# A change to a kernel

A Trainium2 kernel in raw Bass. Each change is traced through the code before it is run; then its result is given, and at the end why.

## The inputs

From the reference program:

~~~python
kernel_name = 'mk_adj_ffn_d1_adj_r2_3ca6a2'
_drawn_inputs = setup_inputs
def setup_inputs(seed: int=0):
    np.random.seed(seed)
    _w = jnp.asarray
    def _rec_inputs():
        import jax
        import jax.numpy as jnp
        _gk = jax.random.key(seed)
        x = -0.0002928 + 1 * jax.random.normal(jax.random.fold_in(_gk, 1), (128, 128, 128), jnp.float32)
        _a = jax.random.bernoulli(jax.random.fold_in(_gk, 2), 0.125, (128, 128))
        adj = _a.astype(jnp.int32)
        return (x, adj)
    x, adj = _rec_inputs()
    def _L0_gnn_setup():
        import jax, jax.numpy as jnp
        import numpy as np
        LEAKY_ALPHA = 0.2
        key = jax.random.key(seed)
        k1, k2, k3, k4 = jax.random.split(key, 4)
        B, N, Fin, Fout = (8, 1024, 128, 128)
        h = jax.random.normal(k1, (B, N, Fin), dtype=jnp.float32)
        adj = jax.random.randint(k2, (N, N), 0, 2, dtype=jnp.int32)
        W = jax.random.normal(k3, (Fin, Fout), dtype=jnp.float32) * (1.414 * (6.0 / (Fin + Fout)) ** 0.5)
        a = jax.random.normal(k4, (2 * Fout, 1), dtype=jnp.float32) * (1.414 * (6.0 / (2 * Fout + 1)) ** 0.5)
        return {'h': h, 'adj': adj, 'W': W, 'a': a}
    _L0_gnn_all = _L0_gnn_setup()
    _L0_gnn_in = {k: v for k, v in _L0_gnn_all.items() if k in ('W', 'a')}
    del _L0_gnn_all
    def _L0_ffn_setup():
        import jax, jax.numpy as jnp
        import numpy as np
        TOP_K = 2
        LN_EPS = 1e-05
        key = jax.random.key(seed)
        ks = jax.random.split(key, 8)
        B, S, D, E, H = (16, 512, 128, 8, 512)
        x = jax.random.normal(ks[0], (B, S, D), dtype=jnp.float32)
        Wr = jax.random.normal(ks[1], (D, E), dtype=jnp.float32) * 0.1
        br = jnp.zeros((E,), dtype=jnp.float32)
        ln_g = jnp.ones((E, D), dtype=jnp.float32)
        ln_b = jnp.zeros((E, D), dtype=jnp.float32)
        W1 = jax.random.normal(ks[2], (E, D, H), dtype=jnp.float32) * (1.0 / np.sqrt(D))
        b1 = jnp.zeros((E, H), dtype=jnp.float32)
        W2 = jax.random.normal(ks[3], (E, H, D), dtype=jnp.float32) * (1.0 / np.sqrt(H))
        b2 = jnp.zeros((E, D), dtype=jnp.float32)
        return {'x': x, 'Wr': Wr, 'br': br, 'ln_g': ln_g, 'ln_b': ln_b, 'W1': W1, 'b1': b1, 'W2': W2, 'b2': b2}
    _L0_ffn_all = _L0_ffn_setup()
    _L0_ffn_in = {k: v for k, v in _L0_ffn_all.items() if k in ('Wr', 'br', 'ln_g', 'ln_b', 'W1', 'b1', 'W2', 'b2')}
    del _L0_ffn_all
    return {'x': x, 'adj': adj, 'L0_gnn_W': _L0_gnn_in['W'], 'L0_gnn_a': _L0_gnn_in['a'], 'L0_ffn_Wr': _L0_ffn_in['Wr'], 'L0_ffn_br': _L0_ffn_in['br'], 'L0_ffn_ln_g': _L0_ffn_in['ln_g'], 'L0_ffn_ln_b': _L0_ffn_in['ln_b'], 'L0_ffn_W1': _L0_ffn_in['W1'], 'L0_ffn_b1': _L0_ffn_in['b1'], 'L0_ffn_W2': _L0_ffn_in['W2'], 'L0_ffn_b2': _L0_ffn_in['b2']}
def setup_inputs(seed=0):
    import zlib
    import numpy as np
    out = dict(_drawn_inputs(seed))
    spreads = {'L0_ffn_br': (0.0, 0.1),
     'L0_ffn_ln_g': (1.0, 0.2),
     'L0_ffn_ln_b': (0.0, 0.286),
     'L0_ffn_b1': (0.0, 0.288),
     'L0_ffn_b2': (0.0, 0.1)}
    factors = {}
    for name, (base, spread) in spreads.items():
        noise = np.random.default_rng([zlib.crc32(name.encode()), seed]).standard_normal(out[name].shape)
        drawn = base * np.exp(spread * noise) if base else spread * noise
        out[name] = jnp.asarray(drawn.astype(out[name].dtype))
    for name, factor in factors.items():
        out[name] = (out[name] * factor).astype(out[name].dtype)
    return out
~~~

## The kernel

This version passes the check below. Parts that the changes do not touch are left out, as marked.

~~~python
import concourse.bass as bass
from concourse import mybir
from contextlib import ExitStack
F32 = mybir.dt.float32
F16 = mybir.dt.float16
BF16 = mybir.dt.bfloat16
I32 = mybir.dt.int32
ALU = mybir.AluOpType
ACT = mybir.ActivationFunctionType
AXX = mybir.AxisListType.X
B, N, D = 128, 128, 128
E, H = 8, 512
HC = H // 128
GB = 4
NG = B // GB
CB = 8
BLK = 4 * GB
PAIRS = 2 * B * N
TP = 512
TC = TP // 128
NT = PAIRS // TP + E
RB, YB = 4, 2
CAP = B * N + TP
META = 4
ROW = D + META
EPS = 1e-5
ROUTE = 20
SLOPE = 0.2
GUESS = float(0x5f3759df)
NEG = -1e30
WS = 64.0
def program(nc, x, adj, W, a, Wr, br, ln_g, ln_b, W1, b1, W2, b2, out):
    ctx = ExitStack()
    with ctx:
        def sb(name, shape, dt=F32):
            return ctx.enter_context(nc.sbuf_tensor(name, shape, dt))
        def sem(name):
            return ctx.enter_context(nc.semaphore(name))
        rows_d = nc.dram_tensor("rows_d", [E * CAP + TP, ROW], I32).ap()
        y_d = nc.dram_tensor("y_d", [PAIRS, D], F32).ap()
        ps = ctx.enter_context(nc.psum_tensor("ps", [128, 8, 512], F32))
        def bank(n):
            return ps[:, n, :].rearrange("p (b d) -> p b d", b=GB)
# ... lines 44 to 46 left out
        ident = sb("ident", [128, 128])
        ident16 = sb("ident16", [128, 128], F16)
        ones_b = sb("ones_b", [128, 128], BF16)
        tri_b = sb("tri_b", [128, 128], BF16)
        ones2 = sb("ones2", [2, 128], F16)
        rev = sb("rev", [128, E])
        ecap = sb("ecap", [128, E])
        ids = sb("ids", [128, B], I32)
        pad = sb("pad", [128, ROW], I32)
        tile_no = sb("tile_no", [128, NT])
        iota_i = sb("iota_i", [128, 2 * E + NT], I32)
        zero8 = sb("zero8", [128, E])
        adj_i = sb("adj_i", [128, 128], I32)
        mask_bias = sb("mask_bias", [128, 128])
        mask_b = sb("mask_b", [128, 128], BF16)
# ... lines 62 to 74 left out
        w_stage = sb("w_stage", [128, 2, H])
        w1h = sb("w1h", [128, E * H], F16)
        w1l = sb("w1l", [128, E * H], F16)
        w2h = sb("w2h", [128, E * H], F16)
        w2l = sb("w2l", [128, E * H], F16)
        b1c = sb("b1c", [128, E * HC])
        b2_f = sb("b2_f", [1, E * D])
        b2_h = sb("b2_h", [1, E * D], F16)
        b2_l = sb("b2_l", [1, E * D], F16)
        b2_hl = sb("b2_hl", [2, E * D], F16)
        arena = sb("arena", [128, 10 * 2 * GB * 128])
        h, hT, wh, e_sc, p, pT, hp, ex, xn, xnT = (
            arena[:, n * 2 * GB * 128:(n + 1) * 2 * GB * 128].rearrange("p (a b d) -> p a b d", a=2, b=GB)
            for n in range(10))
# ... lines 89 to 97 left out
        veps = sb("veps", [128, 2, 3 * GB])
        half_bits = sb("half_bits", [128, 3 * GB], I32)
        guess = sb("guess", [128, 3 * GB])
        root = sb("root", [128, 3 * GB])
# ... lines 102 to 107 left out
        lg = sb("lg", [128, BLK, E])
        lg2 = sb("lg2", [128, BLK, E])
        eq = sb("eq", [128, BLK, E])
        top1 = sb("top1", [128, BLK])
        top2 = sb("top2", [128, BLK])
        pick = sb("pick", [128, 2, BLK])
        oh1 = sb("oh1", [128, BLK, E])
        oh2 = sb("oh2", [128, BLK, E])
        both = sb("both", [128, BLK, E], BF16)
        blk_sum = sb("blk_sum", [128, E])
        seen = sb("seen", [128, E])
        seen_b = sb("seen_b", [128, E], BF16)
        gap = sb("gap", [128, BLK])
        egap = sb("egap", [128, BLK])
        den = sb("den", [128, BLK])
        rk = sb("rk", [128, BLK, E])
        pos = sb("pos", [128, 2, BLK])
        meta = sb("meta", [128, BLK, META])
        row_out = sb("row_out", [128, 4, GB, ROW], I32)
        idx = sb("idx", [128, 2, 2 * GB], I32)
        til_i = sb("til_i", [128, E], I32)
        til = sb("til", [128, E])
        t0 = sb("t0", [128, E + 1])
        jump = sb("jump", [128, E])
        past = sb("past", [128, NT])
        rf = sb("rf", [128, NT])
        ef = sb("ef", [128, NT])
        code = sb("code", [128, NT])
        tabs = sb("tabs", [1, 2 * NT + E], I32)
        row_in = sb("row_in", [128, RB, TC, ROW], I32)
        rT = sb("rT", [128, 2, 2 * TP], F16)
        yw = sb("yw", [128, YB, TC, D])
        is_first = sb("is_first", [128, TC])
        w_sel = sb("w_sel", [128, RB, TC])
        y_idx = sb("y_idx", [128, RB, TC], I32)
        s_const = sem("s_const")
        s_w_rows = sem("s_w_rows")
# ... lines 145 to 191 left out
        s_vq = sem("s_vq")
        s_scales = sem("s_scales")
        s_xn = sem("s_xn")
        s_xn_hi = sem("s_xn_hi")
        s_xn_lo = sem("s_xn_lo")
        s_xT_ps = sem("s_xT_ps")
        s_xT = sem("s_xT")
        s_l_ps = sem("s_l_ps")
        s_l = sem("s_l")
        s_route = sem("s_route")
        s_gap = sem("s_gap")
        s_egap = sem("s_egap")
        s_both = sem("s_both")
        s_seen = sem("s_seen")
        s_rank_ps = sem("s_rank_ps")
        s_rows = sem("s_rows")
        s_cnt_ps = sem("s_cnt_ps")
        s_tab_chain = sem("s_tab_chain")
        s_tab = sem("s_tab")
        s_pads = sem("s_pads")
        s_rT_ps = sem("s_rT_ps")
        s_rT = sem("s_rT")
        s_up_ps = sem("s_up_ps")
        s_gelu = sem("s_gelu")
        s_hid_hi = sem("s_hid_hi")
        s_hid_lo = sem("s_hid_lo")
        s_down_ps = sem("s_down_ps")
        s_yw = sem("s_yw")
        s_c_half = sem("s_c_half")
        s_c_sum = sem("s_c_sum")
        s_stored = sem("s_stored")
        s_scat = [sem(f"s_scat{n}") for n in range(2)]
        s_rows_in = [sem(f"s_rows_in{n}") for n in range(RB)]
        s_y_out = [sem(f"s_y_out{n}") for n in range(YB)]
        s_y_in = [sem(f"s_y_in{n}") for n in range(2)]
        def since(n, first):
            return not isinstance(n, int) or n >= first
        class Chain:
            def __init__(self, eng, sem, base, steps):
                self.eng, self.sem, self.base, self.steps, self.n = eng, sem, base, steps, 0
            def __call__(self, ins):
                self.step(ins)
                self.wait()
            def step(self, ins):
                self.n += 1
                ins.then_inc(self.sem, 1)
            def wait(self):
                self.eng.wait_ge(self.sem, self.base + self.n)
            def end(self):
                assert self.n == self.steps, self.n
        def group(g):
            return not isinstance(g, int) or 0 <= g < NG
        def of(g, b=None):
            return bass.ds(g * GB, GB) if b is None else bass.ds(g * GB + b, 1)
        def x1_of(g, b):
            return x1[:, of(g, b), :].rearrange("p a d -> p (a d)")
        LOOP_A = 8
        TURNS_A = (NG - 4 - LOOP_A) // 4
        def phase_a(eng, slot):
            for s in range(-4, LOOP_A):
                slot(s, s % 4, (s - 5) // 4)
            with eng.Fori(0, TURNS_A) as i:
                for k in range(4):
                    slot(i * 4 + (LOOP_A + k), (LOOP_A + k) % 4, i + (LOOP_A - 4) // 4)
            for s in range(LOOP_A + 4 * TURNS_A, NG + 5):
                slot(s, s % 4, (s - 5) // 4)
        def routes(s, k):
            return k == 1 and not (isinstance(s, int) and s < 5)
        FIRST_B = RB
        TURNS_B = (NT - FIRST_B - 2) // RB
        def phase_b(eng, slot):
            for s in range(-2, FIRST_B):
                slot(s, s % RB)
            with eng.Fori(0, TURNS_B) as i:
                for k in range(RB):
                    slot(i * RB + (FIRST_B + k), k)
            for s in range(FIRST_B + RB * TURNS_B, NT):
                slot(s, s % RB)
        def tile(t):
            return not isinstance(t, int) or 0 <= t < NT
        def ps_rT(q):
            return ps[:, q, :].bitcast(F16)
        ps_up = ps[:, 2:6, :]
        def ps_y(q):
            return ps[:, 6 + q, :].rearrange("p (s d) -> p s d", s=TC)
        def hid(q):
            return arena[:, q * HC * TP:(q + 1) * HC * TP].rearrange("p (c t) -> p c t", c=HC)
        def part_of(n):
            first = 2 * HC * TP + n * HC * TP // 2
            return arena[:, first:first + HC * TP // 2].bitcast(F16).rearrange("p (c t) -> p c t", c=HC)
        def hid_h(q):
            return part_of(2 * q)
        def hid_l(q):
            return part_of(2 * q + 1)
        def y_in(q):
            return (w1h, w1l)[q][:, :].bitcast(F32).rearrange("p (b d) -> p b d", b=CB)
        block = ctx.enter_context(nc.Block())
        @block.sync
        def _(sp):
            xv = x.rearrange("b n d -> n b d")
            def load_x(i):
                if since(i, 1):
                    sp.wait_ge(s_x_in, i * 16)
                v = bass.ds(i * CB, CB)
                sp.dma_start(x1[:, v, :], xv[:, v, :]).then_inc(s_x_in, 16)
            load_x(0)
            load_x(1)
            for dst, src in [(adj_i[:, :], adj), (w_gnn[:, :], W), (wr[:, :], Wr),
# ... lines 300 to 303 left out
                             (b2_f[:, :], b2.rearrange("(o e) d -> o (e d)", o=1))]:
                sp.dma_start(dst, src).then_inc(s_w_rows, 16)
            for n in range(2 * E):
                if n >= 1:
                    sp.wait_ge(s_w_staged, 16 * n)
                if n >= 2:
                    sp.wait_ge(s_w_lo, n - 1)
                if n >= 2 and n % 2 == 0:
                    sp.wait_ge(s_b1_mm, n // 2)
                if n % 2 == 0:
                    src, dst = W1[n // 2], w_stage[:, 0, :]
                else:
                    src = W2[n // 2].rearrange("(c p) d -> p c d", p=128)
                    dst = w_stage[:, 1, :].rearrange("p (c d) -> p c d", c=HC)
                sp.dma_start(dst, src).then_inc(s_w_staged, 16)
                if n in (5, 9):
                    load_x(2 if n == 5 else 3)
            sp.wait_ge(s_b2_parts, 2)
            sp.dma_start(b2_hl[0:1, :], b2_h[:, :]).then_inc(s_b2_moved, 16)
            sp.dma_start(b2_hl[1:2, :], b2_l[:, :]).then_inc(s_b2_moved, 16)
            with sp.Fori(4, B // CB) as i:
                load_x(i)
            sp.wait_ge(s_tab, 1)
            for q in range(2):
                sp.wait_ge(s_scat[q], 128 * (NG // 2))
            no_pair = pad[:, :].rearrange("p (c r) -> p c r", c=1).to_broadcast([128, TP // 128, ROW])
            for e in range(E):
                n_e = sp.value_load(tabs[0:1, 2 * NT + e:2 * NT + e + 1], min_val=0, max_val=B * N)
                sp.dma_start(rows_d[bass.ds(n_e + e * CAP, TP), :].rearrange("(c p) r -> p c r", p=128),
                             no_pair).then_inc(s_pads, 16)
            sp.dma_start(rows_d[E * CAP:E * CAP + TP, :].rearrange("(c p) r -> p c r", p=128),
                         no_pair).then_inc(s_pads, 16)
            sp.wait_ge(s_pads, 16 * (E + 1))
            def load_rows(t, k):
                r = sp.value_load(tabs[0:1, bass.ds(t, 1)], min_val=0, max_val=E * CAP)
                sp.dma_start(row_in[:, k, :, :], rows_d[bass.ds(r, TP), :].rearrange("(c p) r -> p c r", p=128))\
                    .then_inc(s_rows_in[k], 16)
            for k in range(RB):
                load_rows(k, k)
            with sp.Fori(1, NT // RB) as i:
                for k in range(RB):
                    sp.wait_ge(s_sel, i * (3 * RB) + 3 * (k - RB + 1))
                    load_rows(i * RB + k, k)
            for q in range(YB):
                sp.wait_ge(s_y_out[q], 16 * TC * NT // YB)
            yv = y_d.rearrange("(b n k) d -> n b (k d)", n=N, k=2)
            ov = out.rearrange("b n d -> n b d")
            def load_y(c, q):
                sp.dma_start(y_in(q), yv[:, bass.ds(c * CB, CB), :]).then_inc(s_y_in[q], 16)
            def store(c):
                sp.wait_ge(s_c_sum, c + 1)
                v = bass.ds(c * CB, CB)
                sp.dma_start(ov[:, v, :], x1[:, v, :]).then_inc(s_stored, 16)
            for q in range(2):
                load_y(q, q)
            with sp.Fori(0, B // CB // 2 - 1) as i:
                for q in range(2):
                    store(i * 2 + q)
                    load_y(i * 2 + (2 + q), q)
            for q in range(2):
                store(B // CB - 2 + q)
            sp.wait_ge(s_stored, 16 * (B // CB))
        @block.gpsimd
        def _(pool):
            for t, v in ((ident, 0.0), (tri_b, 1.0), (ones_b, 1.0), (ones2, 1.0), (ones_row, 1.0),
                         (seen, 0.0), (zero8, 0.0)):
                pool.memset(t[:, :], v).then_inc(s_const, 1)
            pool.memset(pad[:, 0:D], 0).then_inc(s_const, 1)
            pool.memset(pad[:, D:D + 1].bitcast(F32), PAIRS + 1.0).then_inc(s_const, 1)
            pool.memset(pad[:, D + 1:ROW], 0).then_inc(s_const, 1)
            pool.iota(ids[:, :], pattern=[[2 * N, B]], base=1, channel_multiplier=2).then_inc(s_const, 1)
            pool.iota(iota_i[:, 0:E], pattern=[[-1, E]], base=E, channel_multiplier=0).then_inc(s_const, 1)
            pool.iota(iota_i[:, E:2 * E], pattern=[[CAP, E]], base=0, channel_multiplier=0).then_inc(s_const, 1)
            pool.iota(iota_i[:, 2 * E:], pattern=[[1, NT]], base=0, channel_multiplier=0).then_inc(s_const, 1)
            pool.wait_ge(s_const, 14)
            pool.affine_select(out=ident[:, :], in_=ident[:, :], compare_op=ALU.not_equal, fill=1.0, base=0,
                               pattern=[[-1, 128]], channel_multiplier=1).then_inc(s_const, 1)
            pool.affine_select(out=tri_b[:, :], in_=tri_b[:, :], compare_op=ALU.is_gt, fill=0.0, base=0,
                               pattern=[[1, 128]], channel_multiplier=-1).then_inc(s_const, 1)
            def slot(s, k, j):
                g, q = s - 5, (k - 5) % 2
                if group(g):
                    pool.wait_ge(s_rows, g + 1)
                    pool.nop(nofuse=True)
                    for n in range(2 * GB):
                        pool.indirect_dma_start(
                            rows_d[:, :], bass.IndirectOffsetOnAxis(ap=idx[:, q, n:n + 1], axis=0),
                            row_out[:, (k + 3) % 4, n % GB, :], None).then_inc(s_scat[q], 16)
            phase_a(pool, slot)
            def slot_b(s, k):
                if tile(s) and not (isinstance(s, int) and s < 0):
                    pool.wait_ge(s_yw, s + 1)
                    pool.nop(nofuse=True)
                    for c in range(TC):
                        pool.indirect_dma_start(
                            y_d[:, :],
                            bass.IndirectOffsetOnAxis(ap=y_idx[:, k, c:c + 1], axis=0),
                            yw[:, k % YB, c, :], None, bounds_check=PAIRS - 1,
                            oob_is_err=False).then_inc(s_y_out[k % YB], 16)
            phase_b(pool, slot_b)
        @block.scalar
        def _(act):
            def slot(s, k, j):
                if isinstance(s, int) and 0 <= s + 3 < E:
                    e = s + 3
                    act.wait_ge(s_cols, 2)
# ... lines 410 to 415 left out
                if group(g):
                    act.wait_ge(s_wh_ps, g + 1)
                    if since(g, 2):
                        act.wait_ge(s_att_ps, g - 1)
                    act.copy(wh[:, q, :, :], ps_wh).then_inc(s_wh, 1)
# ... lines 421 to 432 left out
                if group(g):
                    act.wait_ge(s_s_ps, g + 1)
                    if since(g, 2):
                        act.wait_ge(s_leaky, g - 1)
                    act.activation(e_sc[:, q, :, :], ps_s, ACT.Relu, scale=SLOPE - 1.0).then_inc(s_relu, 1)
# ... lines 438 to 457 left out
                if group(g):
                    act.wait_ge(s_scales, g + 1)
                    if since(g, 2):
                        act.wait_ge(s_xT_ps, g - 1)
                        act.wait_ge(s_xn_lo, g - 1)
                    act.nop(nofuse=True)
                    for b in range(GB):
                        last = act.activation(xn[:, q, b, :], x1_of(g, b), ACT.Identity, bias=nbias2[:, q, b:b + 1],
                                              scale=rtot[:, q, b:b + 1])
                    last.then_inc(s_xn, 1)
                g, q = s + 3, (k + 3) % 2
                if group(g):
# ... lines 470 to 481 left out
            def slot_b(s, k):
                t, q = s + 2, k % 2
                if tile(t):
                    act.wait_ge(s_rT_ps, t + 1)
                    if since(t, 2):
                        act.wait_ge(s_up_ps, 2 * t - 2)
                    act.copy(rT[:, q, :], ps_rT(q)).then_inc(s_rT, 1)
                t, q = s + 1, (k + 1) % 2
                if tile(t):
                    e = act.value_load(tabs[0:1, bass.ds(t + NT, 1)], min_val=0, max_val=E - 1)
                    if since(t, 2):
                        act.wait_ge(s_hid_lo, 2 * t - 2)
                    for half in range(2):
                        act.wait_ge(s_up_ps, 2 * t + (half + 1))
                        act.nop(nofuse=True)
                        for c in range(half * HC // 2, (half + 1) * HC // 2):
                            last = act.activation(hid(q)[:, c, :], ps_up[:, c, :], ACT.Gelu,
                                                  bias=b1c[:, bass.ds(e * HC + c, 1)], scale=1.0 / WS)
                        last.then_inc(s_gelu, 1)
                t, q = s, k % 2
                if tile(t):
                    act.wait_ge(s_down_ps, t + 1)
                    act.wait_ge(s_sel, 3 * t + 3)
                    r = k % YB
                    if since(t, YB):
                        act.wait_ge(s_y_out[r], (t - r) * (16 * TC // YB))
                    for c in range(TC):
                        last = act.activation(yw[:, r, c, :], ps_y(q)[:, c, :], ACT.Copy,
                                              scale=w_sel[:, k, c:c + 1])
                    last.then_inc(s_yw, 1)
            phase_b(act, slot_b)
        @block.vector
        def _(dve):
            def spread(ap, shape, dim):
                return ap.unsqueeze(dim).to_broadcast(shape)
            dve.wait_ge(s_const, 16)
# ... lines 518 to 529 left out
            dve.memset(veps[:, :, :], 1.0).then_inc(s_veps_set, 1)
            dve.tensor_scalar(b2_h[:, :], b2_f[:, :], WS, None, ALU.mult).then_inc(s_b2_parts, 1)
            dve.wait_ge(s_b2_parts, 1)
            dve.scalar_tensor_tensor(b2_l[:, :], b2_f[:, :], WS, b2_h[:, :], ALU.mult, ALU.subtract).then_inc(s_b2_parts, 1)
            dve.wait_ge(s_cols_T, 1)
            dve.tensor_copy(cols[:, 0:50], ps[:, 0, 0:50]).then_inc(s_cols, 1)
            dve.wait_ge(s_cols, 1)
            dve.tensor_scalar(g_ws[:, :], cols[:, 32:40], WS, None, ALU.mult).then_inc(s_cols, 1)
            dve.wait_ge(s_wT_T, 1)
            dve.tensor_copy(w_gnnT[:, :], ps[:, 1, 0:128]).then_inc(s_wT, 1)
# ... lines 540 to 545 left out
            def stats(g, q, st, s_stats):
                dve.nop(nofuse=True)
                for b in range(GB):
                    last = dve.bn_stats(st[:, q, b, :], x1_of(g, b))
                last.then_inc(s_stats, 1)
            def mean_variance(g, q, st, mv, s_stats, s_aggr):
                dve.wait_ge(s_stats, g + 1)
                dve.nop(nofuse=True)
                for b in range(GB):
                    last = dve.bn_aggr(mv[:, q, b, :], st[:, q, b, :])
                last.then_inc(s_aggr, 1)
            ALLE = [128, BLK, E]
            def picks(j, c):
                dve.wait_ge(s_l, j * 4 + 4)
                c(dve.tensor_tensor(lg[:, :, :], lg[:, :, :], spread(br_rep[:, :], ALLE, 1), ALU.add))
                for src, top, oh, n in ((lg, top1, oh1, 0), (lg2, top2, oh2, 1)):
                    c(dve.tensor_reduce(top[:, :], src[:, :, :], AXX, ALU.max))
                    c(dve.tensor_tensor(eq[:, :, :], src[:, :, :], spread(top[:, :], ALLE, 2), ALU.is_equal))
                    c(dve.tensor_tensor(eq[:, :, :], eq[:, :, :], spread(rev[:, :], ALLE, 1), ALU.mult))
                    c(dve.tensor_reduce(pick[:, n, :], eq[:, :, :], AXX, ALU.max))
                    c(dve.tensor_tensor(oh[:, :, :], spread(pick[:, n, :], ALLE, 2), spread(rev[:, :], ALLE, 1),
                                        ALU.is_equal))
                    if n == 0:
                        c(dve.scalar_tensor_tensor(lg2[:, :, :], oh1[:, :, :], -3e38, lg[:, :, :], ALU.mult, ALU.add))
                        dve.tensor_copy(seen_b[:, :], seen[:, :]).then_inc(s_seen, 1)
                dve.tensor_tensor(both[:, :, :], oh1[:, :, :], oh2[:, :, :], ALU.add).then_inc(s_both, 1)
                dve.tensor_tensor(gap[:, :], top2[:, :], top1[:, :], ALU.subtract).then_inc(s_gap, 1)
            def places(j, c, k, ids_of):
                dve.wait_ge(s_both, j + 1)
                c(dve.tensor_reduce(blk_sum[:, :], both[:, :, :].rearrange("p b e -> p e b"), AXX, ALU.add))
                dve.tensor_tensor(seen[:, :], seen[:, :], blk_sum[:, :], ALU.add)
                dve.wait_ge(s_egap, j + 1)
                c(dve.tensor_scalar(den[:, :], egap[:, :], 1.0, None, ALU.add))
                c(dve.reciprocal(den[:, :], den[:, :]))
                c(dve.tensor_scalar(den[:, :], den[:, :], 1.0 / WS, None, ALU.mult))
                c(dve.tensor_tensor(meta[:, :, 3], den[:, :], egap[:, :], ALU.mult))
                dve.tensor_tensor(meta[:, :, 2], den[:, :], meta[:, :, 3], ALU.subtract)
                dve.tensor_copy(meta[:, :, 1], pick[:, 0, :])
                dve.tensor_copy(meta[:, :, 0], ids[:, ids_of])
                dve.wait_ge(s_rank_ps, j + 1)
                c(dve.tensor_tensor(rk[:, :, :], ps_r, spread(ecap[:, :], ALLE, 1), ALU.add))
                dve.tensor_tensor(eq[:, :, :], rk[:, :, :], oh1[:, :, :], ALU.mult)
                c(dve.tensor_tensor(lg2[:, :, :], rk[:, :, :], oh2[:, :, :], ALU.mult))
                dve.tensor_reduce(pos[:, 0, :], eq[:, :, :], AXX, ALU.add)
                c(dve.tensor_reduce(pos[:, 1, :], lg2[:, :, :], AXX, ALU.add))
            def rows(g, q, k):
                if since(g, 2):
                    dve.wait_ge(s_scat[q], (g - q) * 64)
                dve.wait_ge(s_xn_lo, g + 1)
                dve.tensor_copy(row_out[:, k, :, D:ROW].bitcast(F32), meta[:, k * GB:(k + 1) * GB, :])
                dve.tensor_copy(idx[:, q, :].rearrange("p (n b) -> p n b", n=2),
                                pos[:, :, k * GB:(k + 1) * GB]).then_inc(s_rows, 1)
            def slot(s, k, j):
                if isinstance(s, int) and 0 <= s + 3 < E:
                    e = s + 3
                    v = slice(e * H, (e + 1) * H)
                    dve.wait_ge(s_w_hi, 2 * e + 1)
                    dve.scalar_tensor_tensor(w1l[:, v], w_stage[:, 0, :], g_ws[:, e:e + 1], w1h[:, v],
                                             ALU.mult, ALU.subtract).then_inc(s_w_lo, 1)
                    dve.wait_ge(s_w_hi, 2 * e + 2)
                    dve.scalar_tensor_tensor(w2l[:, v], w_stage[:, 1, :], WS, w2h[:, v],
                                             ALU.mult, ALU.subtract).then_inc(s_w_lo, 1)
                    if e == E - 1:
                        dve.wait_ge(s_b1_mm, E)
                        dve.tensor_tensor(b1c[:, :], ps[:, 7, 0:E * HC], cols[:, 0:E * HC], ALU.add).then_inc(s_b1c, 1)
                q, q1 = k % 2, (k + 1) % 2
                roots = group(s + 3) or group(s - 1)
                v = veps[:, q1, :]
                if roots:
                    r = Chain(dve, s_root, (s + 3) * 9, 9)
                if group(s):
                    dve.wait_ge(s_p, s + 1)
                    dve.reciprocal(rsm[:, q, :], sm[:, q, :]).then_inc(s_rsm, 1)
                if roots:
                    if group(s + 3):
                        dve.wait_ge(s_veps1, s + 4)
                    if group(s - 1):
                        dve.wait_ge(s_vqe, s)
                    r.step(dve.tensor_scalar(half_bits[:, :], v.bitcast(I32), 1, None, ALU.logical_shift_right))
                if group(s + 1):
                    dve.wait_ge(s_relu, s + 2)
                    if since(s, 1):
                        dve.wait_ge(s_pT_ps, s)
                    dve.tensor_tensor(p[:, q1, :, :], ps_s, e_sc[:, q1, :, :], ALU.add).then_inc(s_leaky, 1)
                if roots:
                    r.wait()
                    r.step(dve.tensor_scalar(guess[:, :].bitcast(I32), half_bits[:, :], -1.0, GUESS, ALU.mult, ALU.add))
                if group(s):
                    dve.wait_ge(s_rsm, s + 1)
# ... lines 635 to 640 left out
                if group(s + 1):
                    dve.wait_ge(s_leaky, s + 2)
                    dve.tensor_reduce(nmx[:, q1, :], p[:, q1, :, :], AXX, ALU.max, negate=True).then_inc(s_nmx, 1)
                if roots:
                    r.wait()
                    r.step(dve.scalar_tensor_tensor(root[:, :], root[:, :], -0.1875, v, ALU.mult, ALU.mult))
                if group(s + 4):
                    dve.wait_ge(s_x_in, (s + 4 - q) * 8 + 16)
                    stats(s + 4, q, st1, s_stats1)
                if roots:
                    r.wait()
                    r.step(dve.scalar_tensor_tensor(root[:, :], root[:, :], 0.5625, guess[:, :], ALU.add, ALU.mult))
                if group(s - 2):
                    dve.wait_ge(s_l_ps, s - 1)
                    dve.tensor_tensor(lg[:, (k + 2) % 4 * GB:((k + 2) % 4 + 1) * GB, :], ps_l,
                                      spread(unsc[:, q, :], [128, GB, E], 2), ALU.mult).then_inc(s_l, 1)
                if roots:
                    r.wait()
                    r.step(dve.tensor_tensor(guess[:, :], root[:, :], root[:, :], ALU.mult))
                if group(s):
                    dve.wait_ge(s_ex, s + 1)
                    dve.scalar_tensor_tensor(x1[:, of(s), :], ex[:, q, :, :], 1.0, x1[:, of(s), :],
                                             ALU.min, ALU.add).then_inc(s_elu, 1)
                if roots:
                    r.wait()
                    r.step(dve.scalar_tensor_tensor(ratio[:, :], guess[:, :], 64 / 9, v, ALU.mult, ALU.mult))
                if group(s + 4):
                    mean_variance(s + 4, q, st1, mv1, s_stats1, s_aggr1)
                if roots:
                    r.wait()
                    r.step(dve.scalar_tensor_tensor(guess[:, :], ratio[:, :], -10 / 3, ratio[:, :], ALU.add, ALU.mult))
                if group(s):
                    dve.wait_ge(s_elu, s + 1)
                    dve.scalar_tensor_tensor(x1[:, of(s), :], hp[:, q, :, :], 0.0, x1[:, of(s), :],
                                             ALU.max, ALU.add).then_inc(s_x1, 1)
                if roots:
                    r.wait()
                    r.step(dve.scalar_tensor_tensor(rinv[:, q1, :], guess[:, :], 5.0, root[:, :], ALU.add, ALU.mult))
                if group(s + 4):
                    dve.wait_ge(s_aggr1, s + 5)
                    dve.tensor_scalar(veps[:, q, 0:GB], mv1[:, q, :, 1], EPS, None, ALU.add).then_inc(s_veps1, 1)
                if roots:
                    r.wait()
                    r.end()
                if group(s + 3):
                    dve.scalar_tensor_tensor(nbias1[:, q1, :], mv1[:, q1, :, 0], -1.0, rinv[:, q1, 0:GB],
                                             ALU.mult, ALU.mult).then_inc(s_nbias1, 1)
                if group(s - 1):
                    dve.tensor_tensor(rtot[:, q1, :], rinv[:, q1, GB:2 * GB], rinv[:, q1, 2 * GB:], ALU.mult).then_inc(s_rtot, 1)
                    dve.tensor_tensor(unsc[:, q1, :], veps[:, q1, 2 * GB:], rinv[:, q1, 2 * GB:], ALU.mult)
                if group(s):
                    dve.wait_ge(s_x1, s + 1)
                    stats(s, q, st2, s_stats2)
                if group(s - 1):
                    dve.wait_ge(s_rtot, s)
                    dve.scalar_tensor_tensor(nbias2[:, q1, :], mv2[:, q1, :, 0], -1.0, rtot[:, q1, :],
                                             ALU.mult, ALU.mult).then_inc(s_scales, 1)
                if routes(s, k):
                    c = Chain(dve, s_route, j * ROUTE, ROUTE)
                    picks(j, c)
                if group(s):
                    mean_variance(s, q, st2, mv2, s_stats2, s_aggr2)
                if group(s - 2):
                    g, kg = s - 2, (k + 2) % 4
                    dve.wait_ge(s_xn, g + 1)
                    if since(g, 4):
                        dve.wait_ge(s_scat[q], (g - q - 2) * 64)
                    hi, lo = (row_out[:, kg, :, n * D // 2:(n + 1) * D // 2].bitcast(F16) for n in range(2))
                    dve.tensor_copy(hi, xn[:, q, :, :]).then_inc(s_xn_hi, 1)
                if group(s):
                    dve.wait_ge(s_aggr2, s + 1)
                    dve.tensor_scalar(veps[:, q, GB:2 * GB], mv2[:, q, :, 1], EPS, None, ALU.add).then_inc(s_veps2, 1)
                if group(s - 2):
                    dve.wait_ge(s_xn_hi, g + 1)
                    dve.tensor_tensor(lo, xn[:, q, :, :], hi, ALU.subtract).then_inc(s_xn_lo, 1)
                if group(s):
                    dve.wait_ge(s_veps2, s + 1)
                    dve.reciprocal(rec2[:, q, :], veps[:, q, GB:2 * GB]).then_inc(s_rec2, 1)
                if routes(s, k):
                    places(j, c, k, bass.ds(j * BLK, BLK))
                    c.end()
                if group(s):
                    dve.wait_ge(s_rec2, s + 1)
                    dve.tensor_tensor(veps[:, q, 2 * GB:], rec2[:, q, :], mv2[:, q, :, 1], ALU.mult).then_inc(s_vq, 1)
                if group(s - 5):
                    rows(s - 5, q1, (k + 3) % 4)
                if group(s):
                    dve.wait_ge(s_vq, s + 1)
                    dve.tensor_scalar(veps[:, q, 2 * GB:], veps[:, q, 2 * GB:], EPS, None, ALU.add).then_inc(s_vqe, 1)
            phase_a(dve, slot)
            c = Chain(dve, s_tab_chain, 0, 33)
            c(dve.tensor_copy(seen_b[:, :], seen[:, :]))
            dve.wait_ge(s_cnt_ps, 1)
            dve.memset(t0[:, 0:1], 0.0)
            dve.tensor_copy(tabs[:, 2 * NT:], ps[0:1, 7, 0:E])
            c(dve.tensor_scalar(til_i[:, :], ps[:, 7, 0:E], TP - 1.0, None, ALU.add))
            c(dve.tensor_scalar(til_i[:, :], til_i[:, :], TP.bit_length() - 1, None, ALU.logical_shift_right))
            c(dve.tensor_copy(til[:, :], til_i[:, :]))
            c(dve.tensor_tensor_scan(t0[:, 1:], til[:, :], zero8[:, :], 0.0, ALU.add, ALU.add))
            c(dve.tensor_scalar(jump[:, :], til[:, :], -float(TP), float(CAP), ALU.mult, ALU.add))
            c(dve.memset(ef[:, :], 0.0))
            c(dve.tensor_scalar(rf[:, :], tile_no[:, :], float(TP), None, ALU.mult))
            for e in range(1, E):
                c(dve.tensor_scalar(past[:, :], tile_no[:, :], t0[:, e:e + 1], None, ALU.is_ge))
                c(dve.tensor_tensor(ef[:, :], ef[:, :], past[:, :], ALU.add))
                c(dve.scalar_tensor_tensor(rf[:, :], past[:, :], jump[:, e - 1:e], rf[:, :], ALU.mult, ALU.add))
            c(dve.tensor_scalar(past[:, :], tile_no[:, :], t0[:, E:E + 1], None, ALU.is_lt))
            c(dve.scalar_tensor_tensor(rf[:, :], rf[:, :], -float(E * CAP), past[:, :], ALU.add, ALU.mult))
            c(dve.tensor_scalar(tabs[:, 0:NT], rf[0:1, :], float(E * CAP), None, ALU.add))
            c(dve.tensor_scalar(code[:, :], ef[:, :], -1.0, float(E), ALU.mult, ALU.add))
            c.end()
            dve.tensor_copy(tabs[:, NT:2 * NT], ef[0:1, :]).then_inc(s_tab, 1)
            def slot_b(s, k):
                t, q, kr = s + 1, (k + 1) % 2, (k + 1) % RB
                if tile(t):
                    meta_in = row_in[:, kr, :, D:ROW].bitcast(F32)
                    dve.wait_ge(s_rT_ps, t + 1)
                    if since(t, RB):
                        dve.wait_ge(s_y_out[kr % YB], (t - kr) * (16 * TC // YB) + (kr // YB + 1 - RB // YB) * 16 * TC)
                    dve.nop(nofuse=True)
                    dve.tensor_scalar(is_first[:, :], meta_in[:, :, 1], code[:, bass.ds(t, 1)], None,
                                      ALU.is_equal).then_inc(s_sel, 1)
                    dve.wait_ge(s_sel, 3 * t + 1)
                    dve.tensor_tensor(y_idx[:, kr, :], meta_in[:, :, 0], is_first[:, :], ALU.subtract)
                    dve.tensor_tensor(w_sel[:, kr, :], meta_in[:, :, 2], is_first[:, :], ALU.mult).then_inc(s_sel, 1)
                    dve.wait_ge(s_sel, 3 * t + 2)
                    dve.tensor_tensor(w_sel[:, kr, :], w_sel[:, kr, :], meta_in[:, :, 3], ALU.add).then_inc(s_sel, 1)
                if tile(t):
                    if since(t, 2):
                        dve.wait_ge(s_down_ps, t - 1)
                    for half in range(2):
                        v = slice(half * HC // 2, (half + 1) * HC // 2)
                        dve.wait_ge(s_gelu, 2 * t + (half + 1))
                        dve.tensor_copy(hid_h(q)[:, v, :], hid(q)[:, v, :]).then_inc(s_hid_hi, 1)
                        dve.wait_ge(s_hid_hi, 2 * t + (half + 1))
                        dve.tensor_tensor(hid_l(q)[:, v, :], hid(q)[:, v, :], hid_h(q)[:, v, :],
                                          ALU.subtract).then_inc(s_hid_lo, 1)
            phase_b(dve, slot_b)
            with dve.Fori(0, B // CB // 2) as i:
# ... lines 780 to 787 left out
        def _(pe):
# ... lines 789 to 797 left out
            def transposes(dst, src, q):
                for b in range(GB):
                    last = pe.transpose(dst[:, b, :], src[:, q, b, :], ident[:, :])
                return last
            def slot(s, k, j):
# ... lines 803 to 846 left out
                if routes(s, k):
# ... lines 848 to 850 left out
                    if not (isinstance(j, int) and j == 0):
                        if since(j, 1):
                            pe.wait_ge(s_route, j * ROUTE)
                    pe.matmul(ps_r, ones_b[:, :], seen_b[:, :].unsqueeze(1).to_broadcast([128, BLK, E]),
                              start=True, stop=False)
# ... lines 856 to 862 left out
                if group(g):
                    pe.wait_ge(s_xn, g + 1)
                    if since(g, 1):
                        pe.wait_ge(s_xT, g)
                    transposes(ps_xT, xn, q).then_inc(s_xT_ps, 1)
                    pe.wait_ge(s_xT, g + 1)
                    if since(g, 1):
# ... lines 870 to 879 left out
            def expert(t, k):
                e = expert_of.get(k)
                if e is None:
                    e = pe.value_load(tabs[0:1, bass.ds(t + NT, 1)], min_val=0, max_val=E - 1)
                expert_of.clear()
                expert_of[k] = e
                return e
            def slot_b(s, k):
                t, q, kr = s + 2, k % 2, (k + 2) % RB
                if tile(t):
                    pe.wait_ge(s_rows_in[kr], (t - kr) * (16 // RB) + 16)
                    if since(t, 2):
                        pe.wait_ge(s_rT, t - 1)
                    for part in range(2):
                        for c in range(TC):
                            n = part * TC + c
                            last = pe.transpose(ps_rT(q)[:, n * 128:(n + 1) * 128],
                                                row_in[:, kr, c, part * (D // 2):(part + 1) * (D // 2)].bitcast(F16), ident16[:, :])
                    last.then_inc(s_rT_ps, 1)
                t, q = s + 1, (k + 1) % 2
                if tile(t):
                    e = expert(t, (k + 1) % RB)
                    pe.wait_ge(s_rT, t + 1)
                    if since(t, 1):
                        pe.wait_ge(s_gelu, 2 * t)
                    for c in range(HC):
                        v = bass.ds(e * H + c * 128, 128)
                        pe.matmul(ps_up[:, c, :], w1h[:, v], rT[:, q, 0:TP], start=True, stop=False)
                        pe.matmul(ps_up[:, c, :], w1h[:, v], rT[:, q, TP:], start=False, stop=False)
                        last = pe.matmul(ps_up[:, c, :], w1l[:, v], rT[:, q, 0:TP], start=False, stop=True)
                        if c % (HC // 2) == HC // 2 - 1:
                            last.then_inc(s_up_ps, 1)
                t, q = s, k % 2
                if tile(t):
                    e = expert(t, k)
                    pe.wait_ge(s_hid_lo, 2 * t + 2)
                    if since(t, 2):
                        pe.wait_ge(s_yw, t - 1)
                    pe.matmul(ps_y(q), ones2[:, :], b2_hl[:, bass.ds(e * D, D)].unsqueeze(1).to_broadcast([2, TC, D]),
                              start=True, stop=False)
                    for c in range(HC):
                        v = bass.ds(e * H + c * D, D)
                        for part, w in ((hid_h, w2h), (hid_l, w2h), (hid_h, w2l)):
                            for n in range(TC):
                                last = pe.matmul(ps_y(q)[:, n, :], part(q)[:, c, n * 128:(n + 1) * 128], w[:, v],
                                                 start=False, stop=c == HC - 1 and w is w2l and n == TC - 1)
                    last.then_inc(s_down_ps, 1)
            phase_b(pe, slot_b)
_INS = ['x', 'adj', 'L0_gnn_W', 'L0_gnn_a', 'L0_ffn_Wr', 'L0_ffn_br', 'L0_ffn_ln_g', 'L0_ffn_ln_b', 'L0_ffn_W1',
        'L0_ffn_b1', 'L0_ffn_W2', 'L0_ffn_b2']
_OUTS = [((B, N, D), 'float32')]
def kernel(**inputs):
# ... lines 932 to 937 left out
    for name in _INS:
        v = _np.ascontiguousarray(inputs[name])
        arrays[f"in_{name}_dram"] = v
        args.append(nc.dram_tensor(f"in_{name}_dram", v.shape, _mybir.dt.from_np(v.dtype), kind="ExternalInput").ap())
    for i, (shape, dtype) in enumerate(_OUTS):
        dt = _mybir.dt.from_np(_np.dtype(dtype))
        args.append(nc.dram_tensor(f"out_{i}_dram", shape, dt, kind="ExternalOutput").ap())
# ... lines 945 to 949 left out
~~~

## The check

Each version is built for the chip and then run in the instruction-level simulator with its race detector on. The run must end, and the outputs must be finite and agree with the reference within bounds. A version can fail by a data race, a semaphore race, a deadlock, NaN or inf, wrong values, a read of memory that it has not written, or a refusal by the build. The simulator fills memory that was never written with NaN and refuses most reads of bytes that still belong to an earlier tile.

## Change 1, to the kernel above

~~~diff
--- before.py
+++ after.py
@@ -24,7 +24,7 @@
 META = 4
 ROW = D + META
 EPS = 1e-5
-ROUTE = 20
+ROUTE = 19
 SLOPE = 0.2
 GUESS = float(0x5f3759df)
 NEG = -1e30
@@ -124,7 +124,7 @@
         pos = sb("pos", [128, 2, BLK])
         meta = sb("meta", [128, BLK, META])
         row_out = sb("row_out", [128, 4, GB, ROW], I32)
-        idx = sb("idx", [128, 2, 2 * GB], I32)
+        idx = sb("idx", [128, 4, 2 * GB], I32)
         til_i = sb("til_i", [128, E], I32)
         til = sb("til", [128, E])
         t0 = sb("t0", [128, E + 1])
@@ -204,6 +204,7 @@
         s_both = sem("s_both")
         s_seen = sem("s_seen")
         s_rank_ps = sem("s_rank_ps")
+        s_pos = sem("s_pos")
         s_rows = sem("s_rows")
         s_cnt_ps = sem("s_cnt_ps")
         s_tab_chain = sem("s_tab_chain")
@@ -220,7 +221,7 @@
         s_c_half = sem("s_c_half")
         s_c_sum = sem("s_c_sum")
         s_stored = sem("s_stored")
-        s_scat = [sem(f"s_scat{n}") for n in range(2)]
+        s_scat = [sem(f"s_scat{n}") for n in range(4)]
         s_rows_in = [sem(f"s_rows_in{n}") for n in range(RB)]
         s_y_out = [sem(f"s_y_out{n}") for n in range(YB)]
         s_y_in = [sem(f"s_y_in{n}") for n in range(2)]
@@ -324,8 +325,8 @@
             with sp.Fori(4, B // CB) as i:
                 load_x(i)
             sp.wait_ge(s_tab, 1)
-            for q in range(2):
-                sp.wait_ge(s_scat[q], 128 * (NG // 2))
+            for q in range(4):
+                sp.wait_ge(s_scat[q], 128 * (NG // 4))
             no_pair = pad[:, :].rearrange("p (c r) -> p c r", c=1).to_broadcast([128, TP // 128, ROW])
             for e in range(E):
                 n_e = sp.value_load(tabs[0:1, 2 * NT + e:2 * NT + e + 1], min_val=0, max_val=B * N)
@@ -381,14 +382,15 @@
             pool.affine_select(out=tri_b[:, :], in_=tri_b[:, :], compare_op=ALU.is_gt, fill=0.0, base=0,
                                pattern=[[1, 128]], channel_multiplier=-1).then_inc(s_const, 1)
             def slot(s, k, j):
-                g, q = s - 5, (k - 5) % 2
-                if group(g):
+                g = s - 5
+                if group(g):
+                    pool.wait_ge(s_xn_lo, g + 1)
                     pool.wait_ge(s_rows, g + 1)
                     pool.nop(nofuse=True)
                     for n in range(2 * GB):
                         pool.indirect_dma_start(
-                            rows_d[:, :], bass.IndirectOffsetOnAxis(ap=idx[:, q, n:n + 1], axis=0),
-                            row_out[:, (k + 3) % 4, n % GB, :], None).then_inc(s_scat[q], 16)
+                            rows_d[:, :], bass.IndirectOffsetOnAxis(ap=idx[:, (k + 3) % 4, n:n + 1], axis=0),
+                            row_out[:, (k + 3) % 4, n % GB, :], None).then_inc(s_scat[(k + 3) % 4], 16)
             phase_a(pool, slot)
             def slot_b(s, k):
                 if tile(s) and not (isinstance(s, int) and s < 0):
@@ -587,13 +589,10 @@
                 dve.tensor_tensor(eq[:, :, :], rk[:, :, :], oh1[:, :, :], ALU.mult)
                 c(dve.tensor_tensor(lg2[:, :, :], rk[:, :, :], oh2[:, :, :], ALU.mult))
                 dve.tensor_reduce(pos[:, 0, :], eq[:, :, :], AXX, ALU.add)
-                c(dve.tensor_reduce(pos[:, 1, :], lg2[:, :, :], AXX, ALU.add))
-            def rows(g, q, k):
-                if since(g, 2):
-                    dve.wait_ge(s_scat[q], (g - q) * 64)
-                dve.wait_ge(s_xn_lo, g + 1)
+                dve.tensor_reduce(pos[:, 1, :], lg2[:, :, :], AXX, ALU.add).then_inc(s_pos, 1)
+            def rows(k):
                 dve.tensor_copy(row_out[:, k, :, D:ROW].bitcast(F32), meta[:, k * GB:(k + 1) * GB, :])
-                dve.tensor_copy(idx[:, q, :].rearrange("p (n b) -> p n b", n=2),
+                dve.tensor_copy(idx[:, k, :].rearrange("p (n b) -> p n b", n=2),
                                 pos[:, :, k * GB:(k + 1) * GB]).then_inc(s_rows, 1)
             def slot(s, k, j):
                 if isinstance(s, int) and 0 <= s + 3 < E:
@@ -609,6 +608,8 @@
                         dve.wait_ge(s_b1_mm, E)
                         dve.tensor_tensor(b1c[:, :], ps[:, 7, 0:E * HC], cols[:, 0:E * HC], ALU.add).then_inc(s_b1c, 1)
                 q, q1 = k % 2, (k + 1) % 2
+                if group(s - 5) and k != 1:
+                    rows((k + 3) % 4)
                 roots = group(s + 3) or group(s - 1)
                 v = veps[:, q1, :]
                 if roots:
@@ -654,6 +655,13 @@
                     dve.wait_ge(s_l_ps, s - 1)
                     dve.tensor_tensor(lg[:, (k + 2) % 4 * GB:((k + 2) % 4 + 1) * GB, :], ps_l,
                                       spread(unsc[:, q, :], [128, GB, E], 2), ALU.mult).then_inc(s_l, 1)
+                g, kg = s - 3, (k + 1) % 4
+                if group(g):
+                    dve.wait_ge(s_xn, g + 1)
+                    if since(g, 4):
+                        dve.wait_ge(s_scat[kg], (g - kg) * 32)
+                    hi, lo = (row_out[:, kg, :, n * D // 2:(n + 1) * D // 2].bitcast(F16) for n in range(2))
+                    dve.tensor_copy(hi, xn[:, q1, :, :]).then_inc(s_xn_hi, 1)
                 if roots:
                     r.wait()
                     r.step(dve.tensor_tensor(guess[:, :], root[:, :], root[:, :], ALU.mult))
@@ -661,6 +669,9 @@
                     dve.wait_ge(s_ex, s + 1)
                     dve.scalar_tensor_tensor(x1[:, of(s), :], ex[:, q, :, :], 1.0, x1[:, of(s), :],
                                              ALU.min, ALU.add).then_inc(s_elu, 1)
+                if group(g):
+                    dve.wait_ge(s_xn_hi, g + 1)
+                    dve.tensor_tensor(lo, xn[:, q1, :, :], hi, ALU.subtract).then_inc(s_xn_lo, 1)
                 if roots:
                     r.wait()
                     r.step(dve.scalar_tensor_tensor(ratio[:, :], guess[:, :], 64 / 9, v, ALU.mult, ALU.mult))
@@ -700,19 +711,9 @@
                     picks(j, c)
                 if group(s):
                     mean_variance(s, q, st2, mv2, s_stats2, s_aggr2)
-                if group(s - 2):
-                    g, kg = s - 2, (k + 2) % 4
-                    dve.wait_ge(s_xn, g + 1)
-                    if since(g, 4):
-                        dve.wait_ge(s_scat[q], (g - q - 2) * 64)
-                    hi, lo = (row_out[:, kg, :, n * D // 2:(n + 1) * D // 2].bitcast(F16) for n in range(2))
-                    dve.tensor_copy(hi, xn[:, q, :, :]).then_inc(s_xn_hi, 1)
                 if group(s):
                     dve.wait_ge(s_aggr2, s + 1)
                     dve.tensor_scalar(veps[:, q, GB:2 * GB], mv2[:, q, :, 1], EPS, None, ALU.add).then_inc(s_veps2, 1)
-                if group(s - 2):
-                    dve.wait_ge(s_xn_hi, g + 1)
-                    dve.tensor_tensor(lo, xn[:, q, :, :], hi, ALU.subtract).then_inc(s_xn_lo, 1)
                 if group(s):
                     dve.wait_ge(s_veps2, s + 1)
                     dve.reciprocal(rec2[:, q, :], veps[:, q, GB:2 * GB]).then_inc(s_rec2, 1)
@@ -722,8 +723,9 @@
                 if group(s):
                     dve.wait_ge(s_rec2, s + 1)
                     dve.tensor_tensor(veps[:, q, 2 * GB:], rec2[:, q, :], mv2[:, q, :, 1], ALU.mult).then_inc(s_vq, 1)
-                if group(s - 5):
-                    rows(s - 5, q1, (k + 3) % 4)
+                if group(s - 5) and k == 1:
+                    dve.wait_ge(s_pos, j + 1)
+                    rows((k + 3) % 4)
                 if group(s):
                     dve.wait_ge(s_vq, s + 1)
                     dve.tensor_scalar(veps[:, q, 2 * GB:], veps[:, q, 2 * GB:], EPS, None, ALU.add).then_inc(s_vqe, 1)
~~~

### Trace

1. Hunks in order.
 - `ROUTE` goes from 20 to 19.
 - `idx` goes from 2 to 4 slots, which adds 64 B per partition.
 - A semaphore `s_pos` is new, and `s_scat` goes from 2 to 4 semaphores.
 - The sync engine waits for 4 scatter semaphores at `128 * (NG // 4)`.
 - The gpsimd slot adds a wait on `s_xn_lo` and indexes `idx` and `s_scat` by `(k + 3) % 4`.
 - In `places`, the last `pos` reduce leaves the chain and increments `s_pos`.
 - `rows` loses its waits on `s_scat` and `s_xn_lo` and indexes `idx` by `k`.
 - `rows` is called at the slot's top for `k != 1`, and late with a wait on `s_pos` for `k == 1`.
 - The hi/lo split of `xn` moves from group s-2, late in the slot, to group s-3, mid-slot, on `xn[:, q1]`.

2. Does the chain count equal 19? In `picks`: the `lg` add is 1, n=0 gives 5 plus the `lg2` step, n=1 gives 5, so 12. In `places`: `blk_sum`, three `den` steps, `meta[:, :, 3]`, `rk` and the `lg2` product give 7. The sum is 19, so `c.end()` holds. Block j has base j*19, so the values stay contiguous.

3. Does PE's reuse of `ps_r` still wait long enough? It waits `s_route, j * ROUTE`, now j*19, which is the `lg2` product of block j-1. That step follows the wait on `rk`, the only printed reader of `ps_r`. For j=1 the value is 19, met after `rk` was complete. The omitted PE lines around it (848 to 850, 856 to 862) cannot be checked.

4. What replaces the chain wait on `pos`? The `pos` reduces read `eq` and `lg2` after the chain wait on the product. `pos[:, 1]` carries `.then_inc(s_pos, 1)`, and `pos[:, 0]` precedes it on the same in-order engine. The DRAIN note in the Trainium skill's VectorE page says a same-engine read after write needs a semaphore. Here the readers are `rows`.
 - s=5: k=1, j=0, `places(0)` raises `s_pos` to 1, and `dve.wait_ge(s_pos, j + 1)` waits for 1 before `rows(0)`. What lies between is the `veps` product, which touches none of these bytes.
 - s=6, 7, 8: `rows(1)`, `rows(2)`, `rows(3)` at the top come after that wait in program order.
 - s=9: first loop trip, `j = i + 1` = 1, so it waits for 2 after the second `places`.
 - s=33: j=7, waits for 8.
 
 `s_pos` is raised only under `routes`, at s=5, 9, ..., 33, which are exactly the slots where `group(s - 5) and k == 1` holds. Each wait has one producer value.

5. Can `places(j+1)` overwrite `meta` or `pos` before block j's last `rows`? Block 0 covers groups 0 to 3, and the last `rows(3)` is at the top of s=8. `places(1)` runs in s=9, later on the same queue, with many waits on completions of instructions in between. The last block's group 31 is taken at s=36, k=0, slot (0+3)%4 = 3, and `phase_a` reaches s=36. This order is closed.

6. Slot indices: g = s-5 gives g%4 = (k+3)%4. For s=5 that is 0, for s=20 (g=15, k=0) it is 3, for s=36 (g=31) it is 3. `rows`, the gpsimd offset AP, `row_out` and `s_scat` all use it. For the split, g = s-3 and kg = (k+1)%4: s=3, k=3 gives 0; s=34, k=2 gives 3 = 31%4. Parity of g is (k+1)%2 = q1, matching `xn[:, q1, :, :]`. The last trip needed is s=34, within range.

7. Are the waits that `rows` lost covered for `idx` and `row_out`? Each group issues 8 DMAs of 16, so 128 on `s_scat[g % 4]`. The split of g waits `(g - kg) * 32`: g=4, kg=0 gives 128; g=15, kg=3 gives 384 = groups 3, 7, 11; g=31, kg=3 gives 896 = 7 groups. That is every group of that slot before g. It stands in slot g+3, while `rows(g)`, which writes `idx[:, kg]` and the meta columns, comes in slot g+5. So the scatters of g-4 have read their `idx` and `row_out` bytes before either is rewritten.

8. Could that DMA wait be met by the wrong increments? The Trainium skill's DMA page warns that two DMAs in flight on one semaphore can fill a count early. At the split of g, group g's scatters are not yet issued, since `rows(g)` follows. The value is the full sum of all issued increments on that semaphore, so no partial count can stand in. The sync engine's final wait is 128*8 = 1024, the full sum again for 8 groups per semaphore.

9. Does gpsimd see the split before scattering? `rows` no longer waits `s_xn_lo`, but the gpsimd slot has `pool.wait_ge(s_xn_lo, g + 1)`. `lo` follows `dve.wait_ge(s_xn_hi, g + 1)`, so hi is complete too. `s_rows` at g+1 covers meta and `idx`, as `rows` increments in group order 0, 1, 2 and so on, one per slot. The increment sits on the `idx` copy, issued after the meta copy on the VectorE queue, which is in order.

10. Is `xn` kept until the later split has read it? ScalarE for group g waits `s_xn_lo, g - 1`, that is lo of g-2, the previous user of that half. The new reader q1 is the same half. PE's transposes are still covered by the `s_xT_ps` wait.

11. Does moving the split make a cycle? ScalarE's xn(g) now needs lo(g-2), produced mid-slot g+1. It already needs `s_scales` for g, produced later in that same slot g+1, so every wait VectorE meets before lo(g-2) was already on the path. VectorE waits for xn(g) in slot g+3 where it waited in slot g+2: later, so looser. The hi copy's `s_scat` wait for g-4 needs `rows(g-4)` in slot g+1, two slots earlier, and gpsimd only waits on VectorE's signals. No cycle appears in the printed lines.

12. Does `g` survive to the `lo` block? Between the two `if group(g)` blocks nothing rebinds `g`, `kg`, `hi` or `lo`. The removed blocks at group s-2 were the only other users. In the Fori body g is an expression, `since` is true, and kg is a Python integer, so `(g - kg) * 32` has the same form as the old arithmetic.

13. Neighbours of the added instructions: between hi and lo stand the root step on `guess` and the elu update of `x1`, neither touching `xn` or `row_out`. The root chain's `r.wait()` still comes before each dependent step. No new operand form appears: `hi`, `lo` and `idx` keep dtypes and shapes, all in SBUF.

14. Phase B: `hid` and `part_of` reach arena float 8191, while `xn` starts at 8192 as the ninth part, so the later split of group 31 at s=34 does not meet them.

15. Weighing: no open fault remains. The riskiest access is `rows` rewriting `idx[:, k, :]` and the meta columns without its own DMA wait; `dve.wait_ge(s_scat[kg], (g - kg) * 32)` two slots earlier closes it. The remaining doubt lies in the omitted ScalarE and PE lines. The forecast is that the version passes.

Verdict before the run: it passes the check (chance of passing: 93 in 100).

### Result

The version passed the check.

## Why change 1 passed

A near version failed with a semaphore race:

~~~text
SemaphoreRace: DVE (I-3596) waits for semaphore $181 s_scat0 >= 128, which can be met by Pool (I-524) (incremented it to 16), Pool (I-527) (incremented it to 32), Pool (I-530) (incremented it to 48), Pool (I-533) (incremented it to 64), Pool (I-536) (incremented it to 80), Pool (I-539) (incremented it to 96), Pool (I-542) (incremented it to 112), Pool (I-545) (incremented it to 128) and also by Pool (I-578) (incremented it to 144), Pool (I-581) (incremented it to 160), Pool (I-584) (incremented it to 176), Pool (I-587) (incremented it to 192), Pool (I-590) (incremented it to 208), Pool (I-593) (incremented it to 224), Pool (I-596) (incremented it to 240), Pool (I-599) (incremented it to 256) [cut]
~~~

From that version to this one:

~~~diff
--- before.py
+++ after.py
@@ -222,5 +222,5 @@
         s_c_sum = sem("s_c_sum")
         s_stored = sem("s_stored")
-        s_scat = [sem(f"s_scat{n}") for n in range(2)]
+        s_scat = [sem(f"s_scat{n}") for n in range(4)]
         s_rows_in = [sem(f"s_rows_in{n}") for n in range(RB)]
         s_y_out = [sem(f"s_y_out{n}") for n in range(YB)]
@@ -326,6 +326,6 @@
                 load_x(i)
             sp.wait_ge(s_tab, 1)
-            for q in range(2):
-                sp.wait_ge(s_scat[q], 128 * (NG // 2))
+            for q in range(4):
+                sp.wait_ge(s_scat[q], 128 * (NG // 4))
             no_pair = pad[:, :].rearrange("p (c r) -> p c r", c=1).to_broadcast([128, TP // 128, ROW])
             for e in range(E):
@@ -383,5 +383,5 @@
                                pattern=[[1, 128]], channel_multiplier=-1).then_inc(s_const, 1)
             def slot(s, k, j):
-                g, q = s - 5, (k - 5) % 2
+                g = s - 5
                 if group(g):
                     pool.wait_ge(s_xn_lo, g + 1)
@@ -391,5 +391,5 @@
                         pool.indirect_dma_start(
                             rows_d[:, :], bass.IndirectOffsetOnAxis(ap=idx[:, (k + 3) % 4, n:n + 1], axis=0),
-                            row_out[:, (k + 3) % 4, n % GB, :], None).then_inc(s_scat[q], 16)
+                            row_out[:, (k + 3) % 4, n % GB, :], None).then_inc(s_scat[(k + 3) % 4], 16)
             phase_a(pool, slot)
             def slot_b(s, k):
@@ -660,5 +660,5 @@
                     dve.wait_ge(s_xn, g + 1)
                     if since(g, 4):
-                        dve.wait_ge(s_scat[q1], (g - q1 - 2) * 64)
+                        dve.wait_ge(s_scat[kg], (g - kg) * 32)
                     hi, lo = (row_out[:, kg, :, n * D // 2:(n + 1) * D // 2].bitcast(F16) for n in range(2))
                     dve.tensor_copy(hi, xn[:, q1, :, :]).then_inc(s_xn_hi, 1)
~~~

The weak place is the wait that guards slot reuse. In this version the split of group 4 stands in DVE slot 7. There `rows(2)` runs earlier, at the slot's top, and its `s_rows` increment frees Pool to scatter group 2.

In the near version groups 0 and 2 shared `s_scat[0]`, and the split waited `(g - q1 - 2) * 64` = 128. Group 0's eight DMAs reach 128 and group 2's eight reach 256. Nothing orders group 2's increments after the wait or after group 0's increments. The message says this of the first pair: `s_scat0 >= 128` can be met by increments to 16 through 128 "and also by" those to 144 through 256.

The deciding rule, that a wait must not be meetable by increments ordered neither after it nor after those it counts, is the checker's, shown in the message. The DMA page gives the chip reason: two DMAs in flight on one semaphore can fill a count before the earlier one has landed.

Here `s_scat` is indexed by `(k + 3) % 4`, and the split waits `s_scat[kg], (g - kg) * 32`. The next increments on group 0's semaphore are group 4's, and `rows(4)` comes in slot 9.

In the kernel before the change the split of group 4 stood in slot 6, ahead of `rows(2)` in slot 7, so two semaphores sufficed.

The trace in hindsight. The forecast was right. Step 8 decided it: "The value is the full sum of all issued increments on that semaphore", because group g's scatters follow `rows(g)`. Step 7's values recount correctly: 128 for group 4, 384 for 15, 896 for 31.

The trace did not say why two semaphores with the wait for 128 no longer sufficed, namely `rows(2)` now preceding the split of group 4. Its step 8 still covers that risk, since the awaited value is the full sum of what has been issued. Step 3 left PE lines around `ps_r` open; the pass settles that doubt for the simulator, while a chip run is not run.

To carry over. When a wait on a shared DMA semaphore moves later in a pipeline, list which groups' increments can already be released by then. The awaited value must be the full sum of the increments that may have been issued on that semaphore, leaving out only those ordered after the wait or after the increments that it counts.
